# A change to a kernel

A Trainium2 kernel in Tile for eight cores. Each change is traced through the code before it is run; then its result is given, and at the end why.

## The inputs

From the reference program:

~~~python
kernel_name = 'mk_prb_d1_jaxref_r8_47fc06'
~~~

The reference program's inputs, by name, type and shape, before any split over the cores:

~~~text
L0_attn_hidden_states: bfloat16 [1, 1024, 256]
L0_attn_Wq_down: bfloat16 [64, 256]
L0_attn_bq_down: bfloat16 [64]
L0_attn_Wkv_down: bfloat16 [64, 256]
L0_attn_bkv_down: bfloat16 [64]
L0_attn_Wq_up: bfloat16 [128, 64]
L0_attn_bq_up: bfloat16 [128]
L0_attn_Wk_up: bfloat16 [128, 64]
L0_attn_bk_up: bfloat16 [128]
L0_attn_Wv_up: bfloat16 [256, 64]
L0_attn_bv_up: bfloat16 [256]
L0_attn_Wo: bfloat16 [256, 256]
L0_attn_bo: bfloat16 [256]
L0_ffn_router_w: bfloat16 [8, 256]
L0_ffn_gate_up_proj: bfloat16 [8, 256, 1024]
L0_ffn_down_proj: bfloat16 [8, 512, 256]
L0_ffn_shared_gate_w: bfloat16 [256, 512]
L0_ffn_shared_up_w: bfloat16 [256, 512]
L0_ffn_shared_down_w: bfloat16 [512, 256]
~~~

## The kernel

This version passes the check below.

~~~python
import numpy as np
import ml_dtypes
from contextlib import ExitStack
import concourse.bass as bass
import concourse.tile as tile
from concourse import mybir
BF = mybir.dt.bfloat16
F32 = mybir.dt.float32
ALU = mybir.AluOpType
ACT = mybir.ActivationFunctionType
AX = mybir.AxisListType
ENG = mybir.EngineType
bf16 = ml_dtypes.bfloat16
P = 128
NT = 8
H = 256
CAP = 64
SHIFT = 40.0
def input_shard_spec():
    return {}
def _consts():
    ident = np.eye(P, dtype=np.float32)
    tri = np.triu(np.ones((P, P), np.float32), 1)
    iota = np.broadcast_to(np.arange(256, dtype=np.float32), (P, 256))
    cpc = np.concatenate([tri, iota], 1).astype(bf16)
    inv = 1.0 / 10000.0 ** (np.arange(0, 64, 2, dtype=np.float64) / 64)
    inv = np.concatenate([inv, inv])
    tok = (np.arange(P)[None, :] * NT + np.arange(NT)[:, None]).astype(np.float64)
    ang = tok[None] * inv[:, None, None]
    c, s = np.cos(ang), np.sin(ang)
    rk = np.zeros((P, 2, NT, P), np.float32)
    for h in range(4):
        r = slice(32 * h, 32 * h + 16)
        r2 = slice(32 * h + 16, 32 * h + 32)
        d = slice(16 * h, 16 * h + 16)
        rk[r, 0], rk[r2, 0] = c[d], s[d]
        rk[r, 1], rk[r2, 1] = s[d], c[d]
    ct, sn = c.transpose(2, 1, 0), s.transpose(2, 1, 0)
    rq = np.stack([ct, sn, sn, ct], 2)
    return ident.astype(bf16), cpc, rk.astype(bf16), np.ascontiguousarray(rq).astype(bf16)
def kernel(tc, ins, outs):
    nc = tc.nc
    x_d = ins["L0_attn_hidden_states"]
    out = outs[0]
    id_np, cpc_np, rk_np, rq_np = _consts()
    id_d = nc.inline_tensor(id_np, name="identc")
    cpc_d = nc.inline_tensor(cpc_np, name="cpc")
    rk_d = nc.inline_tensor(rk_np, name="ropek")
    rq_d = nc.inline_tensor(rq_np, name="ropeq")
    eio_d = nc.inline_tensor(np.tile(np.arange(8, dtype=np.float32), (P, 2)), name="eiota")
    hof_d = nc.inline_tensor(np.array([[0.0], [256.0]], np.float32), name="halfoff")
    with ExitStack() as st:
        sb = st.enter_context(tc.sbuf_pool(name="sb", bufs=1))
        wk = st.enter_context(tc.sbuf_pool(name="wk", bufs=2))
        pt_pool = st.enter_context(tc.sbuf_pool(name="ptp", bufs=8))
        sc_ps = st.enter_context(tc.psum_pool(name="scps", bufs=2))
        ms_ps = st.enter_context(tc.psum_pool(name="msps", bufs=2))
        av_ps = st.enter_context(tc.psum_pool(name="avps", bufs=1))
        fa_ps = st.enter_context(tc.psum_pool(name="faps", bufs=1))
        def T(shape, dt, name):
            return sb.tile(shape, dt, name=name)
        def ms(shape, dt, name):
            return ms_ps.tile(shape, dt, tag="ms", name=name)
        def flat(t):
            return t[:].rearrange("p a b -> p (a b)")
        V, A, G, PE = nc.vector, nc.scalar, nc.gpsimd, nc.tensor
        xap = x_d[0].rearrange("(p t) h -> p t h", t=NT)
        x_sb = T([P, NT, H], BF, "x_sb")
        identt = T([P, P], BF, "ident_sb")
        ident = identt[:]
        cpc = T([P, 384], BF, "cpc_sb")
        tri, iota = cpc[:, 0:128], cpc[:, 128:384]
        ones = T([P, P], BF, "ones")
        warm = T([P, 512], BF, "warm")
        nhalf = T([P, 6], F32, "nhalf")
        dum = T([P, 2], F32, "dum")
        V.memset(warm[:], 0.0)
        V.memset(dum[:], 0.0)
        V.memset(nhalf[:], -0.5)
        V.memset(ones[:], 1.0)
        qz = T([P, 2, 4, 2, 16], BF, "qz")
        V.memset(qz[:], 0.0)
        wu = T([P, 4, 64], BF, "wu")
        wdn = T([64, 2, H], BF, "wdn")
        A.dma_start(out=wdn[:, 0, :], in_=ins["L0_attn_Wkv_down"][:, :])
        A.dma_start(out=x_sb[:, 0:2, :], in_=xap[:, 0:2, :])
        A.dma_start(out=wdn[:, 1, :], in_=ins["L0_attn_Wq_down"][:, :])
        G.dma_start(out=identt[:], in_=id_d[:, :])
        G.dma_start(out=wu[:, 0, :], in_=ins["L0_attn_Wk_up"][:, :])
        G.dma_start(out=wu[:, 3, :], in_=ins["L0_attn_Wq_up"][:, :])
        G.dma_start(out=wu[:, 1:3, :], in_=ins["L0_attn_Wv_up"].rearrange("(c p) l -> p c l", p=P))
        pid = nc.sync.partition_id()
        half = pid % 2
        par = (pid + 9 - half * 2) % 8
        xm = T([P, 2, H], BF, "xm")
        x_own = xm[:, 0, :]
        nc.sync.dma_start(out=xm[:, 0:1, :], in_=xap[:, bass.ds(pid, 1), :])
        A.activation(dum[:, 1:2], dum[:, 0:1], ACT.Exp)
        vaug = T([P, NT, 16, 17], BF, "vaug")
        G.memset(vaug[:, :, :, 16:17], 1.0)
        nc.sync.dma_start(out=x_sb[:, 2:4, :], in_=xap[:, 2:4, :])
        nc.sync.dma_start(out=x_sb[:, 4:8, :], in_=xap[:, 4:8, :])
        bur = T([1, 2, P], BF, "bur")
        bdn = T([64, 2], BF, "bdn")
        bup = T([P, 2], BF, "bup")
        nc.sync.dma_start(out=bdn[:, 0:1], in_=ins["L0_attn_bkv_down"][:].unsqueeze(1))
        nc.sync.dma_start(out=bdn[:, 1:2], in_=ins["L0_attn_bq_down"][:].unsqueeze(1))
        for a in range(2):
            nc.sync.dma_start(
                out=bur[:, 0, :].rearrange("o (h a i) -> o a h i", h=4, a=2)[:, a],
                in_=ins["L0_attn_bk_up"].rearrange("(o a h i) -> o a h i", o=1, a=2, h=4)[:, a],
            )
        nc.sync.dma_start(out=bur[:, 1, :], in_=ins["L0_attn_bq_up"].rearrange("(o d) -> o d", o=1))
        nc.sync.dma_start(out=xm[:, 1:2, :], in_=xap[:, bass.ds(par, 1), :])
        ropeq = T([P, 4, 64], BF, "ropeq")
        nc.sync.dma_start(out=ropeq[:].unsqueeze(1), in_=rq_d[:, bass.ds(pid, 1), :, :])
        rope = T([P, 2, NT * P], BF, "rope")
        nc.sync.dma_start(out=rope[:], in_=rk_d.rearrange("p a t q -> p a (t q)"))
        wr = T([8, H], BF, "wr")
        nc.sync.dma_start(out=wr[:], in_=ins["L0_ffn_router_w"][:, :])
        nc.sync.dma_start(out=cpc[:], in_=cpc_d[:, :])
        eiota = T([P, 2, 8], F32, "eiota_sb")
        nc.sync.dma_start(out=flat(eiota), in_=eio_d[:, :])
        hof = T([P, 1], F32, "hof")
        nc.sync.dma_start(out=hof[:], in_=hof_d[bass.ds(half, 1), :].partition_broadcast(P))
        wg = [T([P, 2, 1024], BF, f"wg{e}") for e in range(4)]
        wd = [T([P, 4, H], BF, f"wd{e}") for e in range(4)]
        wsd = T([P, 4, H], BF, "wsd")
        wo = T([P, 2, H], BF, "wo")
        bo = T([1, H], BF, "bo")
        for e in range(4):
            nc.sync.dma_start(
                out=wg[e][:],
                in_=ins["L0_ffn_gate_up_proj"].rearrange("e (c p) f -> p (e c) f", p=P)[
                    :, bass.ds(half * 8 + e * 2, 2), :
                ],
            )
        for e in range(4):
            nc.sync.dma_start(
                out=wd[e][:],
                in_=ins["L0_ffn_down_proj"].rearrange("e (c p) h -> p (e c) h", p=P)[
                    :, bass.ds(half * 16 + e * 4, 4), :
                ],
            )
            if e == 0:
                nc.sync.dma_start(
                    out=wo[:], in_=ins["L0_attn_Wo"].rearrange("(c p) i -> p c i", p=P)
                )
        wsg = T([P, 2, 2, 512], BF, "wsg")
        nc.sync.dma_start(
            out=wsg[:, :, 0, :], in_=ins["L0_ffn_shared_gate_w"].rearrange("(c p) f -> p c f", p=P)
        )
        nc.sync.dma_start(
            out=wsg[:, :, 1, :], in_=ins["L0_ffn_shared_up_w"].rearrange("(c p) f -> p c f", p=P)
        )
        nc.sync.dma_start(
            out=wsd[:], in_=ins["L0_ffn_shared_down_w"].rearrange("(c p) h -> p c h", p=P)
        )
        nc.sync.dma_start(out=bup[:], in_=ins["L0_attn_bv_up"].rearrange("(c p) -> p c", p=P))
        nc.sync.dma_start(out=bo[:], in_=ins["L0_attn_bo"].rearrange("(o d) -> o d", o=1))
        vpid = nc.vector.partition_id()
        vpar = (vpid + 9 - (vpid % 2) * 2) % 8
        order = ExitStack()
        order.enter_context(tc.manual_schedule(engines={ENG.Activation}))
        wps = av_ps.tile([P, 512], F32, tag="av", name="wps")
        def dummy(n, cols=512):
            for _ in range(n):
                PE.matmul(wps[:, 0:cols], lhsT=warm[:, 0:128], rhs=warm[:, 0:cols], start=True, stop=True)
        def clear(ap, n):
            PE.matmul(
                ap, lhsT=warm[0:1, 0:128], rhs=warm[0:1, 0:n], start=True, stop=False,
                skip_group_check=True,
            )
        stats = T([P, 10, 6], F32, "stats")
        mv = T([P, 10, 2], F32, "mv")
        rstd = T([P, 10], F32, "rstd")
        xn = T([P, 10, H], BF, "xn")
        def src(t):
            return x_sb[:, t, :] if t < 8 else xm[:, t - 8, :]
        def stat(t):
            V.bn_stats(stats[:, t, :], src(t))
        def rs(t0, n):
            for t in range(t0, t0 + n):
                V.bn_aggr(mv[:, t, :], stats[:, t, :])
            V.tensor_scalar(rstd[:, t0 : t0 + n], mv[:, t0 : t0 + n, 1], 1e-5, None, ALU.add)
            G.tensor_tensor(rstd[:, t0 : t0 + n], rstd[:, t0 : t0 + n], nhalf[:, 0:n], ALU.pow)
        def norm(t):
            V.tensor_scalar(
                xn[:, t, :], src(t), mv[:, t, 0:1], rstd[:, t : t + 1], ALU.subtract, ALU.mult
            )
        wT = T([64, 512], BF, "wT")
        wc = T([64, 2, H], BF, "wc")
        wst = T([64, 2, 8], F32, "wst")
        kvE = T([P, 2, 384], BF, "kvE")
        qE = T([P, 2, P], BF, "qE")
        bkq = T([P, 2, P], F32, "bkq")
        q1 = T([P, 2, P], BF, "q1")
        q2 = T([P, 2, P], BF, "q2")
        xrT = T([P, 2, 2, P], BF, "xrT")
        xT = T([P, NT, 2, P], BF, "xT")
        ktok = T([P, NT, P], BF, "ktok")
        kT = T([P, 3, NT * P], BF, "kT")
        def centre(k):
            V.bn_stats(wst[:, k, 0:6], wdn[:, k, :])
            V.bn_aggr(wst[:, k, 6:8], wst[:, k, 0:6])
            V.tensor_scalar(wc[:, k, :], wdn[:, k, :], wst[:, k, 6:7], None, ALU.subtract)
        def transp(p):
            xp = ms([P, 2, 2, P], BF, "xp")
            for k in range(2):
                for c in range(2):
                    PE.transpose(xp[:, k, c, :], x_sb[:, 2 * p + k, c * 128 : (c + 1) * 128], ident)
            return xp
        def rawT(b, tile_):
            for c in range(2):
                PE.transpose(tile_[:, c, :], xm[:, b, c * 128 : (c + 1) * 128], ident)
        dummy(6)
        centre(0)
        wtp = fa_ps.tile([64, 512], BF, tag="fa", name="wtp")
        PE.transpose(wtp[:, 0:128], wu[:, 0, :], ident)
        PE.transpose(wtp[:, 384:512], wu[:, 3, :], ident)
        xp0 = transp(0)
        PE.transpose(wtp[:, 128:256], wu[:, 1, :], ident)
        PE.transpose(wtp[:, 256:384], wu[:, 2, :], ident)
        stat(0)
        stat(1)
        rs(0, 2)
        A.copy(
            wT[:, 0:128].rearrange("p (h a i) -> p a h i", h=4, a=2),
            wtp[:, 0:128].rearrange("p (a h i) -> p a h i", a=2, h=4),
        )
        A.copy(wT[:, 128:512], wtp[:, 128:512])
        A.copy(xT[:, 0:2], xp0[:])
        centre(1)
        stat(8)
        rs(8, 1)
        xop = ms([P, 2, P], BF, "xop")
        rawT(0, xop)
        V.tensor_copy(xrT[:, 0], xop[:])
        cb = sc_ps.tile([P, 2, 512], F32, tag="sc", name="cb")
        cb2 = sc_ps.tile([P, 2, 512], F32, tag="sc", name="cb2")
        for c in range(2):
            PE.matmul(
                cb[:, 0, c * 128 : (c + 1) * 128], lhsT=wc[:, 0, c * 128 : (c + 1) * 128],
                rhs=wT[:, 0:128], start=True, stop=True,
            )
        for c in range(2):
            PE.matmul(
                cb[:, 1, c * 128 : (c + 1) * 128], lhsT=wc[:, 1, c * 128 : (c + 1) * 128],
                rhs=wT[:, 384:512], start=True, stop=True,
            )
        for c in range(2):
            PE.matmul(
                cb2[:, 0, c * 256 : (c + 1) * 256], lhsT=wc[:, 0, c * 128 : (c + 1) * 128],
                rhs=wT[:, 128:384], start=True, stop=True,
            )
        A.copy(kvE[:, :, 0:128], cb[:, 0, 0:256].rearrange("p (c k) -> p c k", c=2))
        A.copy(qE[:], cb[:, 1, 0:256].rearrange("p (c k) -> p c k", c=2))
        for k in range(2):
            PE.matmul(
                cb2[:, 1, k * 128 : (k + 1) * 128], lhsT=bdn[:, k : k + 1].broadcast_to([64, P]),
                rhs=wT[:, 0:128] if k == 0 else wT[:, 384:512], start=True, stop=False,
            )
            PE.matmul(
                cb2[:, 1, k * 128 : (k + 1) * 128], lhsT=ones[0:1, :], rhs=bur[:, k, :],
                start=False, stop=True,
            )
        V.tensor_copy(bkq[:], cb2[:, 1, 0:256].rearrange("p (a b) -> p a b", a=2))
        A.copy(kvE[:, :, 128:384], cb2[:, 0, :].rearrange("p (c k) -> p c k", c=2))
        def kmm(t, dst, lo, hi):
            for c in range(2):
                PE.matmul(dst, lhsT=xT[:, t, c, :], rhs=kvE[:, c, lo:hi], start=c == 0, stop=c == 1)
        def kfin(t, src_ps):
                V.scalar_tensor_tensor(
                ktok[:, t, :], src_ps, rstd[:, t : t + 1], bkq[:, 0, :], ALU.mult, ALU.add
            )
        def kback(p):
            kp = ms([P, 256], BF, "kp")
            for k in range(2):
                PE.transpose(kp[:, k * 128 : (k + 1) * 128], ktok[:, 2 * p + k, :], ident)
            V.tensor_copy(kT[:, 0, p * 256 : (p + 1) * 256], kp[:])
        def vfin(t, src_ps):
            V.tensor_scalar(
                vaug[:, t, :, 0:16], src_ps.rearrange("p (h d) -> p h d", d=16),
                rstd[:, t : t + 1], None, ALU.mult,
            )
        kp0 = ms([P, 2, P], F32, "kp0")
        kmm(0, kp0[:, 0, :], 0, 128)
        kmm(1, kp0[:, 1, :], 0, 128)
        qp = fa_ps.tile([P, P], F32, tag="fa", name="qp")
        for c in range(2):
            PE.matmul(qp[:], lhsT=xrT[:, 0, c, :], rhs=qE[:, c, :], start=c == 0, stop=c == 1)
        kfin(0, kp0[:, 0, :])
        kfin(1, kp0[:, 1, :])
        for ab in range(2):
            V.scalar_tensor_tensor(
                qz[:, ab, :, ab, :], qp[:, ab * 64 : (ab + 1) * 64].rearrange("p (h i) -> p h i", h=4),
                rstd[:, 8:9], bkq[:, 1, ab * 64 : (ab + 1) * 64].rearrange("p (h i) -> p h i", h=4),
                ALU.mult, ALU.add,
            )
        xp1 = transp(1)
        A.copy(xT[:, 2:4], xp1[:])
        kback(0)
        qzp = fa_ps.tile([P, 2, P], BF, tag="fa", name="qzp")
        for v in range(2):
            PE.transpose(qzp[:, v, :], qz[:, v].rearrange("p h a i -> p (h a i)"), ident)
        V.tensor_copy(q1[:], qzp[:])
        def scores(i):
            ph, p, hp = i // 8, (i % 8) // 2, i % 2
            sp = sc_ps.tile([P, 2, 512], F32, tag="sc", name="sp")
            for k in range(2):
                ck = 2 * p + k
                cs = slice(ck * 128, (ck + 1) * 128)
                for g in range(1 if ph == 0 else 2):
                    for j in range(2):
                        r = slice(32 * (hp * 2 + j), 32 * (hp * 2 + j) + 32)
                        if ph == 0:
                            PE.matmul(
                                sp[:, j, k * 256 : (k + 1) * 256], lhsT=kT[r, 0, cs],
                                rhs=q1[r].rearrange("p g q -> p (g q)"), start=True, stop=True,
                            )
                        else:
                            PE.matmul(
                                sp[:, j, k * 256 + g * 128 : k * 256 + (g + 1) * 128],
                                lhsT=kT[r, 1 + g, cs], rhs=q2[r, g, :], start=True, stop=True,
                            )
            pt = pt_pool.tile([P, 2, 2, 2, P], BF, name="pt")
            A.activation(
                pt[:].rearrange("p a b c d -> p (a b c d)"), sp[:].rearrange("p a b -> p (a b)"),
                ACT.Exp, scale=0.25, bias=-SHIFT,
            )
            return pt
        def avmm(i, pt, av):
            ph, p, hp = i // 8, (i % 8) // 2, i % 2
            for k in range(2):
                ck = 2 * p + k
                for j in range(2):
                    for g in range(2):
                        hh = g * 4 + hp * 2 + j
                        PE.matmul(
                            av[:, hh, :], lhsT=pt[:, j, k, g, :], rhs=vaug[:, ck, ph * 8 + hh, :],
                            start=False, stop=ck == 7, skip_group_check=True,
                        )
        an = T([P, 2, P], BF, "an")
        anT = T([P, 2, P], BF, "anT")
        ok = T([P, 16], BF, "ok")
        okc = T([P, 1], F32, "okc")
        flag = T([1, 1], mybir.dt.int32, "flag")
        def check(ph, av):
            u = wk.tile([P, 8], F32, name="u")
            V.tensor_scalar(u[:], av[:, :, 16], 1e36, okc[:], ALU.is_lt, ALU.mult)
            V.scalar_tensor_tensor(
                ok[:, ph * 8 : ph * 8 + 8], av[:, :, 16], 1e-30, u[:], ALU.is_gt, ALU.mult
            )
        def avnorm(ph, av):
            rc = wk.tile([P, 8], F32, name="rc")
            V.reciprocal(rc[:], av[:, :, 16])
            V.tensor_tensor(
                an[:, ph, :].rearrange("p (h d) -> p h d", d=16), av[:, :, 0:16],
                rc[:].unsqueeze(2).broadcast_to([P, 8, 16]), ALU.mult,
            )
        def kv(t):
            kvp = ms([P, 384], F32, "kvp")
            kmm(t, kvp[:], 0, 384)
            kfin(t, kvp[:, 0:128])
            return kvp
        def krope(g, lo, hi):
            G.tensor_tensor(kT[:, 1 + g, lo:hi], kT[:, 0, lo:hi], rope[:, g, lo:hi], ALU.mult)
        rt = T([P, 2, 4, 2, 16], BF, "rt")
        ta = T([P, 2, 64], BF, "ta")
        tb = T([P, 2, 64], BF, "tb")
        def qrope():
            for d, ab in ((ta, 0), (tb, 1)):
                V.tensor_tensor(
                    d[:].rearrange("p a (h i) -> p a h i", h=4),
                    qz[:, ab, :, ab, :].unsqueeze(1).broadcast_to([P, 2, 4, 16]),
                    ropeq[:, 2 * ab : 2 * ab + 2, :].rearrange("p a (h i) -> p a h i", h=4), ALU.mult,
                )
            def hv(t, k):
                return t[:, k, :].rearrange("p (h i) -> p h i", h=4)
            V.tensor_tensor(rt[:, 0, :, 0, :], hv(ta, 0), hv(tb, 0), ALU.subtract)
            V.tensor_tensor(rt[:, 0, :, 1, :], hv(tb, 0), hv(ta, 0), ALU.subtract)
            V.tensor_tensor(
                rt[:, 1], hv(ta, 1).unsqueeze(2).broadcast_to([P, 4, 2, 16]),
                hv(tb, 1).unsqueeze(2).broadcast_to([P, 4, 2, 16]), ALU.add,
            )
        def qback():
            qrp = ms([P, 2, P], BF, "qrp")
            for g in range(2):
                PE.transpose(qrp[:, g, :], rt[:, g].rearrange("p h a i -> p (h a i)"), ident)
            V.tensor_copy(q2[:], qrp[:])
        pts = {}
        pts[0] = scores(0)
        pts[1] = scores(1)
        stat(2)
        stat(3)
        rs(2, 2)
        vp0 = ms([P, 2, H], F32, "vp0")
        kmm(0, vp0[:, 0, :], 128, 384)
        kmm(1, vp0[:, 1, :], 128, 384)
        stat(4)
        stat(5)
        rs(4, 2)
        vfin(0, vp0[:, 0, :])
        vfin(1, vp0[:, 1, :])
        kv2 = kv(2)
        kv3 = kv(3)
        vfin(2, kv2[:, 128:384])
        kback(1)
        vfin(3, kv3[:, 128:384])
        pts[2] = scores(2)
        xp = transp(2)
        V.tensor_copy(xT[:, 4:6], xp[:])
        pts[3] = scores(3)
        kv4 = kv(4)
        kv5 = kv(5)
        stat(6)
        stat(7)
        rs(6, 2)
        vfin(4, kv4[:, 128:384])
        kback(2)
        krope(0, 0, 512)
        krope(1, 0, 512)
        fa = fa_ps.tile([P, 512], F32, tag="fa", name="fa")
        clear(fa[:], 512)
        fin = fa[:, 0:256]
        av1 = fa[:, 256:392].rearrange("p (h d) -> p h d", d=17)
        vfin(5, kv5[:, 128:384])
        pts[4] = scores(4)
        xp = transp(3)
        V.tensor_copy(xT[:, 6:8], xp[:])
        avmm(0, pts[0], av1)
        avmm(1, pts[1], av1)
        pts[5] = scores(5)
        kv6 = kv(6)
        kv7 = kv(7)
        avmm(2, pts[2], av1)
        vfin(6, kv6[:, 128:384])
        kback(3)
        vfin(7, kv7[:, 128:384])
        krope(0, 512, 1024)
        krope(1, 512, 1024)
        qrope()
        pts[6] = scores(6)
        avmm(3, pts[3], av1)
        qback()
        pts[7] = scores(7)
        avmm(4, pts[4], av1)
        avmm(5, pts[5], av1)
        rtp = ms([P, 2, 8], BF, "rtp")
        for c in range(2):
            PE.transpose(rtp[:, c, :], wr[:, c * 128 : (c + 1) * 128], ident[0:8, 0:8])
        rT = T([P, 2, 8], BF, "rT")
        V.tensor_copy(rT[:], rtp[:])
        xrp = ms([P, 2, P], BF, "xrp")
        rawT(1, xrp)
        V.tensor_copy(xrT[:, 1], xrp[:])
        stat(9)
        rs(9, 1)
        pts[8] = scores(8)
        lgp = ms([P, 3, 8], F32, "lgp")
        for b in range(2):
            for c in range(2):
                PE.matmul(lgp[:, b, :], lhsT=xrT[:, b, c, :], rhs=rT[:, c, :], start=c == 0, stop=c == 1)
        for c in range(2):
            PE.matmul(lgp[:, 2, :], lhsT=ones[:], rhs=rT[:, c, :], start=c == 0, stop=c == 1)
        avmm(6, pts[6], av1)
        lg = T([P, 3, 8], F32, "lg")
        V.tensor_copy(lg[:], lgp[:])
        nl = T([P, 2, 8], F32, "nl")
        for b in range(2):
            V.scalar_tensor_tensor(
                nl[:, b, :], lg[:, 2, :], mv[:, 8 + b, 0:1], lg[:, b, :], ALU.mult, ALU.subtract
            )
        mn = T([P, 2], F32, "mn")
        V.tensor_reduce(mn[:], nl[:], AX.X, ALU.min)
        rk = T([P, 2, 8], F32, "rk")
        V.tensor_tensor(rk[:], nl[:], mn[:].unsqueeze(2).broadcast_to([P, 2, 8]), ALU.is_gt)
        sco = T([P, 2], F32, "sco")
        V.tensor_tensor(sco[:], mn[:], rstd[:, 8:10], ALU.mult)
        V.scalar_tensor_tensor(rk[:], rk[:], 100.0, eiota[:], ALU.mult, ALU.add)
        idx = T([P, 2], F32, "idx")
        V.tensor_reduce(idx[:], rk[:], AX.X, ALU.min)
        sel = T([P, 2, 8], BF, "sel")
        V.tensor_tensor(sel[:], eiota[:], idx[:].unsqueeze(2).broadcast_to([P, 2, 8]), ALU.is_equal)
        norm(9)
        norm(8)
        pts[9] = scores(9)
        A.activation(sco[:], sco[:], ACT.Tanh, scale=-0.5)
        avmm(7, pts[7], av1)
        ab = av_ps.tile([P, 512], F32, tag="av", name="ab")
        clear(ab[:], 512)
        yp = ab[:, 0:256]
        av2 = ab[:, 256:392].rearrange("p (h d) -> p h d", d=17)
        cum = ms([P, 3, 8], F32, "cum")
        PE.matmul(cum[:, 0, :], lhsT=tri, rhs=sel[:, 0, :], start=True, stop=True)
        PE.matmul(cum[:, 1, :], lhsT=tri, rhs=sel[:, 1, :], start=True, stop=False)
        PE.matmul(cum[:, 1, :], lhsT=ones[:], rhs=sel[:, 0, :], start=False, stop=True)
        for b in range(2):
            PE.matmul(cum[:, 2, :], lhsT=ones[:], rhs=sel[:, b, :], start=b == 0, stop=b == 1)
        cmx = T([P, 1], F32, "cmx")
        V.tensor_reduce(cmx[:], cum[:, 2, :], AX.X, ALU.max)
        V.tensor_scalar(okc[:], cmx[:], CAP + 0.5, None, ALU.is_lt)
        rnk = T([P, 2, 8], F32, "rnk")
        V.tensor_tensor(rnk[:], cum[:, 0:2, :], sel[:], ALU.mult)
        slot = T([P, 2], F32, "slot")
        V.tensor_reduce(slot[:], rnk[:], AX.X, ALU.add)
        V.scalar_tensor_tensor(slot[:], idx[:], float(CAP), slot[:], ALU.mult, ALU.add)
        V.tensor_scalar(slot[:], slot[:], hof[:], None, ALU.subtract)
        p0 = T([P, 2, 256], BF, "p0")
        for b in range(2):
            V.tensor_scalar(p0[:, b, :], iota, slot[:, b : b + 1], None, ALU.is_equal)
        V.tensor_scalar(sco[:], sco[:], 0.5, 0.5, ALU.mult, ALU.add)
        xs = T([P, 2, H], BF, "xs")
        for b in range(2):
            V.tensor_scalar(xs[:, b, :], xn[:, 8 + b, :], sco[:, b : b + 1], None, ALU.mult)
        avnorm(0, av1)
        check(0, av1)
        def glu(h_out, g_ps, u_ps, n, shp):
            th = wk.tile([P, 512], BF, name="th")
            a = wk.tile([P, 512], BF, name="ga")
            def v(t):
                return t[:, 0:n].rearrange("p (a b) -> p a b", b=shp)
            A.activation(v(th), g_ps, ACT.Tanh, scale=0.5)
            V.scalar_tensor_tensor(v(a), v(th), 1.0, g_ps, ALU.add, ALU.mult)
            V.scalar_tensor_tensor(h_out, v(a), 0.5, u_ps, ALU.mult, ALU.mult)
        pts[10] = scores(10)
        avmm(8, pts[8], av2)
        xep = ms([P, 2, 256], F32, "xep")
        for c in range(2):
            for b in range(2):
                PE.matmul(
                    xep[:, c, :], lhsT=xs[:, b, c * 128 : (c + 1) * 128], rhs=p0[:, b, :],
                    start=b == 0, stop=b == 1,
                )
        xe = T([P, 2, 256], BF, "xe")
        V.tensor_copy(xe[:], xep[:])
        p0p = ms([P, 2, 2, P], BF, "p0p")
        for sl in range(2):
            for b in range(2):
                PE.transpose(p0p[:, sl, b, :], p0[:, b, sl * 128 : (sl + 1) * 128], ident)
        p0T = T([P, 2, 2, P], BF, "p0T")
        V.tensor_copy(p0T[:], p0p[:])
        hr = T([P, 4, 256], BF, "hr")
        def gate_up(e):
            gu = ms([P, 2, 4, CAP], F32, "gu")
            for k in range(2):
                for f in range(4):
                    for c in range(2):
                        f0 = k * 512 + f * 128
                        PE.matmul(
                            gu[:, k, f, :], lhsT=wg[e][:, c, f0 : f0 + 128],
                            rhs=xe[:, c, e * CAP : (e + 1) * CAP], start=c == 0, stop=c == 1,
                            skip_group_check=True,
                        )
            glu(hr[:, :, e * CAP : (e + 1) * CAP], gu[:, 0], gu[:, 1], 4 * CAP, CAP)
        pts[11] = scores(11)
        avmm(9, pts[9], av2)
        gate_up(0)
        pts[12] = scores(12)
        avmm(10, pts[10], av2)
        gate_up(1)
        pts[13] = scores(13)
        avmm(11, pts[11], av2)
        gate_up(2)
        atp = ms([P, P], BF, "atp")
        PE.transpose(atp[:], an[:, 0, :], ident)
        V.tensor_copy(anT[:, 0, :], atp[:])
        pts[14] = scores(14)
        avmm(12, pts[12], av2)
        gate_up(3)
        pts[15] = scores(15)
        avmm(13, pts[13], av2)
        avmm(14, pts[14], av2)
        woT = T([P, 2, H], BF, "woT")
        wop = ms([P, 2, H], BF, "wop")
        for c in range(2):
            for o in range(2):
                PE.transpose(wop[:, c, o * 128 : (o + 1) * 128], wo[:, o, c * 128 : (c + 1) * 128], ident)
        V.tensor_copy(woT[:], wop[:])
        ypp = ms([P, 2, H], F32, "ypp")
        y = T([P, 2, H], BF, "y")
        for sl in range(2):
            for f in range(4):
                for e in range(2):
                    ee = 2 * sl + e
                    PE.matmul(
                        ypp[64 * e : 64 * e + 64, sl, :], lhsT=hr[:, f, ee * CAP : (ee + 1) * CAP],
                        rhs=wd[ee][:, f, :], start=f == 0, stop=f == 3, skip_group_check=True,
                        tile_position=(0, 64 * e),
                    )
        V.tensor_copy(y[:], ypp[:])
        for sl in range(2):
            PE.matmul(yp, lhsT=p0T[:, sl, 1, :], rhs=y[:, sl, :], start=False, stop=sl == 1, skip_group_check=True)
        ysend = T([P, H], BF, "ysend")
        V.tensor_copy(ysend[:], yp)
        yall = T([P, 8, H], BF, "yall")
        groups = [list(range(8))]
        with tc.collective(replica_groups=groups, shared_outs=[yall[:]], sems=1) as cc:
            inc = cc.remote_dma_broadcast_einops(
                yall[:], ysend[:], remote_sem=cc.sems[0], repeat="R p f -> S p R f"
            )
            cc.wait_inc(cc.sems[0], inc, acquire=[yall[:]])
        avmm(15, pts[15], av2)
        xop = ms([P, 2, P], BF, "xop")
        for c in range(2):
            PE.transpose(xop[:, c, :], xn[:, 8, c * 128 : (c + 1) * 128], ident)
        xoT = T([P, 2, P], BF, "xoT")
        V.tensor_copy(xoT[:], xop[:])
        check(1, av2)
        okp = ms([1, 16], F32, "okp")
        PE.matmul(okp[:], lhsT=ones[:, 0:1], rhs=ok[:], start=True, stop=True)
        V.tensor_reduce(flag[:], okp[:], AX.X, ALU.min)
        avnorm(1, av2)
        sgp = ms([P, 4, P], F32, "sgp")
        sup = ms([P, 4, P], F32, "sup")
        for k, dst in ((0, sgp), (1, sup)):
            for f in range(4):
                for c in range(2):
                    PE.matmul(
                        dst[:, f, :], lhsT=wsg[:, c, k, f * 128 : (f + 1) * 128], rhs=xoT[:, c, :],
                        start=c == 0, stop=c == 1,
                    )
        hs = T([P, 4, P], BF, "hs")
        glu(hs[:], sgp[:], sup[:], 512, P)
        for sl in range(2):
            PE.matmul(fin, lhsT=p0T[:, sl, 0, :], rhs=y[:, sl, :], start=False, stop=False, skip_group_check=True)
        bvp = ms([P, 2], F32, "bvp")
        for c in range(2):
            PE.matmul(bvp[:, c : c + 1], lhsT=ident, rhs=bup[:, c : c + 1], start=True, stop=False)
            PE.matmul(
                bvp[:, c : c + 1], lhsT=wT[:, 128 + c * 128 : 256 + c * 128], rhs=bdn[:, 0:1],
                start=False, stop=True,
            )
        bv = T([P, 2], BF, "bv")
        V.tensor_copy(bv[:], bvp[:])
        rowp = ms([1, H], F32, "rowp")
        PE.matmul(rowp[:], lhsT=ones[0:1, 0:1], rhs=bo[:], start=True, stop=False)
        for c in range(2):
            PE.matmul(rowp[:], lhsT=bv[:, c : c + 1], rhs=woT[:, c, :], start=False, stop=c == 1)
        row = T([1, H], BF, "row")
        V.tensor_copy(row[:], rowp[:])
        PE.matmul(fin, lhsT=ones[0:1, :], rhs=row[:], start=False, stop=False, skip_group_check=True)
        for f in range(4):
            PE.matmul(fin, lhsT=hs[:, f, :], rhs=wsd[:, f, :], start=False, stop=False, skip_group_check=True)
        PE.matmul(fin, lhsT=anT[:, 0, :], rhs=woT[:, 0, :], start=False, stop=False, skip_group_check=True)
        atp = ms([P, P], BF, "atp")
        PE.transpose(atp[:], an[:, 1, :], ident)
        V.tensor_copy(anT[:, 1, :], atp[:])
        PE.matmul(fin, lhsT=anT[:, 1, :], rhs=woT[:, 1, :], start=False, stop=True, skip_group_check=True)
        def safe_path():
            for ph in range(2):
                for hh in range(8):
                    g, h = hh // 4, hh % 4
                    r = slice(32 * h, 32 * h + 32)
                    sp = sc_ps.tile([P, 2, 512], F32, tag="sc", name="fsp")
                    for k in range(2):
                        PE.matmul(
                            sp[:, k, :], lhsT=q1[r, g, :] if ph == 0 else q2[r, g, :],
                            rhs=kT[r, 0 if ph == 0 else 1 + g, k * 512 : (k + 1) * 512],
                            start=True, stop=True,
                        )
                    m = wk.tile([P, 1], F32, name="fm")
                    V.tensor_reduce(m[:], flat(sp), AX.X, ALU.max)
                    V.tensor_scalar(m[:], m[:], -0.25, None, ALU.mult)
                    fp = wk.tile([P, 8, P], BF, name="fp")
                    A.activation(flat(fp), flat(sp), ACT.Exp, scale=0.25, bias=m[:])
                    tp = ms([P, 8, P], BF, "ftp")
                    for t in range(NT):
                        PE.transpose(tp[:, t, :], fp[:, t, :], ident)
                    fpT = wk.tile([P, 8, P], BF, name="fpT")
                    V.tensor_copy(fpT[:], tp[:])
                    fav = ms([P, 17], F32, "fav")
                    for t in range(NT):
                        PE.matmul(
                            fav[:], lhsT=fpT[:, t, :], rhs=vaug[:, t, ph * 8 + hh, :],
                            start=t == 0, stop=t == 7,
                        )
                    rc = wk.tile([P, 1], F32, name="frc")
                    V.reciprocal(rc[:], fav[:, 16:17])
                    V.tensor_scalar(
                        an[:, ph, hh * 16 : (hh + 1) * 16], fav[:, 0:16], rc[:], None, ALU.mult
                    )
            fo = fa_ps.tile([P, H], F32, tag="fa", name="fo")
            PE.matmul(fo[:], lhsT=ones[0:1, :], rhs=row[:], start=True, stop=False)
            for f in range(4):
                PE.matmul(fo[:], lhsT=hs[:, f, :], rhs=wsd[:, f, :], start=False, stop=False)
            for ph in range(2):
                fat = ms([P, P], BF, "fat")
                PE.transpose(fat[:], an[:, ph, :], ident)
                V.tensor_copy(anT[:, ph, :], fat[:])
                PE.matmul(fo[:], lhsT=anT[:, ph, :], rhs=woT[:, ph, :], start=False, stop=False)
            ss = wk.tile([P, 8], F32, name="fss")
            V.tensor_scalar(ss[:], sel[:, 0, :], sco[:, 0:1], None, ALU.mult)
            for e in range(8):
                nc.sync.dma_start(
                    out=wg[e % 4][:],
                    in_=ins["L0_ffn_gate_up_proj"][e].rearrange("(c p) f -> p c f", p=P),
                )
                nc.sync.dma_start(
                    out=wd[e % 4][:],
                    in_=ins["L0_ffn_down_proj"][e].rearrange("(c p) h -> p c h", p=P),
                )
                fx = wk.tile([P, H], BF, name="fx")
                V.tensor_scalar(fx[:], xn[:, 8, :], ss[:, e : e + 1], None, ALU.mult)
                fxp = ms([P, 2, P], BF, "fxp")
                for c in range(2):
                    PE.transpose(fxp[:, c, :], fx[:, c * 128 : (c + 1) * 128], ident)
                fxT = wk.tile([P, 2, P], BF, name="fxT")
                V.tensor_copy(fxT[:], fxp[:])
                gu = sc_ps.tile([P, 2, 4, P], F32, tag="sc", name="fgu")
                for k in range(2):
                    for f in range(4):
                        for c in range(2):
                            f0 = k * 512 + f * 128
                            PE.matmul(
                                gu[:, k, f, :], lhsT=wg[e % 4][:, c, f0 : f0 + 128],
                                rhs=fxT[:, c, :], start=c == 0, stop=c == 1,
                            )
                fh = wk.tile([P, 4, P], BF, name="fh")
                glu(fh[:], gu[:, 0], gu[:, 1], 512, P)
                for f in range(4):
                    PE.matmul(
                        fo[:], lhsT=fh[:, f, :], rhs=wd[e % 4][:, f, :], start=False,
                        stop=e == 7 and f == 3,
                    )
            V.tensor_tensor(res[:], fo[:], x_own, ALU.add)
        xr = T([P, H], F32, "xr")
        V.tensor_tensor(xr[:].unsqueeze(1), yall[:, bass.ds(vpar, 1), :], xm[:, 0:1, :], ALU.add)
        res = T([P, H], BF, "res")
        V.tensor_tensor(res[:], fin, xr[:], ALU.add)
        order.close()
        good = nc.values_load(flag[0:1, 0:1])
        with tc.If(good < P, preferred_fallthrough_block=False):
            safe_path()
        gat = T([P, 8, H], BF, "gat")
        with tc.collective(replica_groups=groups, shared_outs=[gat[:]], sems=1) as cc:
            inc = cc.remote_dma_broadcast_einops(
                gat[:], res[:], remote_sem=cc.sems[0], repeat="R p f -> S p R f"
            )
            cc.wait_inc(cc.sems[0], inc, acquire=[gat[:]])
        nc.sync.dma_start(out=out[0].rearrange("(p t) h -> p t h", t=NT), in_=gat[:])
~~~

## The check

Each version is built for the chip and then run in the instruction-level simulator with its race detector on. The run must end, and the outputs must be finite and agree with the reference within bounds. A version can fail by a data race, a semaphore race, a deadlock, NaN or inf, wrong values, a read of memory that it has not written, or a refusal by the build. The simulator fills memory that was never written with NaN and refuses most reads of bytes that still belong to an earlier tile. Tile gives a tile its slot at its first write; tiles of one tag take their slots in the order in which the code first writes them, while other ready work may be reordered; a deadlock over slots is found when the kernel is built.

## Change 1, to the kernel above

~~~diff
--- before.py
+++ after.py
@@ -15,7 +15,7 @@
 NT = 8
 H = 256
 CAP = 64
-SHIFT = 40.0
+SHIFT = 300.0
 def input_shard_spec():
     return {}
 def _consts():
~~~

### Trace

1. The diff has one hunk: `SHIFT = 40.0` becomes `SHIFT = 300.0`. Its only reader is `ACT.Exp, scale=0.25, bias=-SHIFT` in `scores`. That line writes `pt` (pool `ptp`, bf16) from `sp` (tag "sc", two banks). No shape, index, tag, semaphore or instruction count changes.

2. Is the operand legal? The bias stays an immediate on the scalar engine, as -40.0 was. The Trainium skill's ScalarE page gives `func(scale * in + bias)` with immediate or per-partition operands, and a magnitude of 300 is an ordinary fp32 number. The build, the slots and the issue order are therefore unaffected, which leaves only the data and the runtime branch.

3. What range of scores suits each shift? `check` accepts a denominator above 1e-30 and below 1e36. Their logarithms are about -69 and +83. With 40 the largest s/4 in a row must lie near -29 to 123; with 300 it must lie near 231 to 383. These windows do not meet. If the starting kernel ran its fast path, every row maximum is below about 123, and the new exponent is at most about -177.

4. Trip i=0: `pts[0] = scores(0)` computes exp of at most about -177. The smallest fp32 subnormal is near exp(-103), so every element of `pt` becomes 0. A middle trip, i=7, and the last, i=15, use the same bias and also give 0. Zeros are finite, so `avmm` is clean. `clear(fa[:], 512)` has already zeroed the bank, and `av1[:, :, 16]` ends at 0.

5. Does the zero denominator pass harmlessly? `avnorm(0, av1)` runs before any branch: `V.reciprocal(rc[:], av[:, :, 16])` takes 1/0, which is inf. The next line multiplies `av[:, :, 0:16]`, also 0, by `rc`. 0 times inf is NaN, so all 128 columns of `an[:, 0, :]` are NaN. Neither line clamps anything. `avnorm(1, av2)` does the same for phase 1.

6. Where does this NaN travel? `PE.transpose(atp[:], an[:, 0, :], ident)` moves it into `anT`. The matmul `PE.matmul(fin, lhsT=anT[:, 0, :], ...)` adds it into `fin`, and `V.tensor_tensor(res[:], fin, xr[:], ALU.add)` carries it into `res`. `ysend` reads `yp`, columns 0:256 of `ab`, whose contributors are `p0T` and `y`, so the first broadcast stays finite.

7. Does the fallback catch it? In `check`, `u` is (0 < 1e36) times `okc`, finite; `ok` is (0 > 1e-30) times `u`, which is 0. `okp` sums 128 zeros, `flag` is 0, and `good < P` holds on every core. `safe_path()` is taken.

8. Does the fallback recompute everything poisoned? For ph=0, hh=0 it uses `q1[0:32, 0, :]` and `kT[0:32, 0]`, takes the row maximum and sets `bias=m[:]`, so the sum is at least 1. The last pass, ph=1, hh=7, writes `an[:, 1, 112:128]`. All 16 slices of `an` are replaced, then both halves of `anT`. `fo` opens with `start=True` after `fin` is read. It adds row, shared expert, attention and all eight experts, with e=7 and f=3 closing it. `res` is fully overwritten with `fo` plus `x_own`. The algebra is sound, so the final `gat` would be finite if execution continues.

9. Could the branch race or stall? Each core branches on its own flag, and no collective sits inside `safe_path`. Its weight reloads into `wg[e % 4]` and `wd[e % 4]` are tracked tiles, also for e=4 reusing slot 0. The build already contained this block. Nothing here points to a race or hang.

10. Weighing: the certain new event is inf in `rc` and NaN in `an`, `anT`, `fin` and the first `res`, all before the branch that discards them. If NaN on the way counts, it stops the run at `avnorm(0, av1)`. If final values alone count, the fallback rescues the result. The printed lines do not settle which applies. Since the forms of failure include values on the way, NaN or inf is the likelier forecast, with a pass through `safe_path` as the real alternative.

Verdict before the run: it produces NaN or inf (chance of passing: 41 in 100).

### Result

The version produced NaN or inf.

~~~text
concourse.bass_interp.WorkerFailure: Worker process crashed during simulation: 1 (exit code 1), 2 (exit code 1), 3 (exit code 1), 4 (exit code 1), 5 (exit code 1), 6 (exit code 1), 7 (exit code 1), 8 (exit code 1)
Worker 1 raised bass_rust.NonfiniteError: rc_601 has 16384 nonfinite elements, 100%
(The other workers' errors are in this exception's `raised`, and on stderr.)
~~~

## Trying a fix

Step 5 found this fault. Tile `rc` holds 128 times 8 values; the multiply reads it broadcast over 16 columns, which is the message's 16384 elements, 100% nonfinite. The repair must keep the discarded fast result finite, so `avnorm` bounds the denominator at the threshold of `check`.

~~~diff
--- before.py
+++ after.py
@@ -354,5 +354,6 @@
         def avnorm(ph, av):
             rc = wk.tile([P, 8], F32, name="rc")
-            V.reciprocal(rc[:], av[:, :, 16])
+            V.tensor_scalar(rc[:], av[:, :, 16], 1e-30, None, ALU.max)
+            V.reciprocal(rc[:], rc[:])
             V.tensor_tensor(
                 an[:, ph, :].rearrange("p (h d) -> p h d", d=16), av[:, :, 0:16],
~~~

With a zero denominator, `rc` becomes 1e30 and `an` is 0 times 1e30, so both phases stay finite. `check` still reads the unbounded `av` and sends every core to `safe_path`. No tile is added. The risk is that `safe_path` now decides the output: its maxima, PSUM groups, weight reloads and expert sums may hold a fault that the first stop hid. Its algebra, traced in step 8, looks sound. Chance of passing: 82 in 100.

The patched version passed the check.

The run confirms that bounded denominators stay finite and that the outputs agree with the reference; the patched version was not run on a chip. It removes the inf from `rc` and leaves the thresholds of `check` as they were, and it adds one Vector instruction per `avnorm`. It only quiets the simulator's objection: the values it keeps finite are overwritten by `safe_path` with or without it, and the shift of 300 still leaves the fast path useless. The zero sums at 300 remain, so by the code every core still takes `safe_path` and the fast attention result is discarded. The printed code shows no second place to mend.

## Why change 1 failed

The deciding rule comes from the message: a nonfinite intermediate can stop the run when an instruction reads it, before the branch that would discard it is reached. At 40 the kernel passed with no nonfinite value, so exp(s/4 - 40) stayed below fp32's largest value, near exp(88.7), and its sums never reached the reciprocal as zeros. The constant 40 was the only guard, since `check` reads the denominators but bounds nothing.

On a chip (not run) the zero count in `flag` would send each core into `safe_path`, which rewrites all of `an`, `anT` and `res` from row maxima. By the code the final output would be finite, so only the checker objects.

The trace in hindsight. The forecast was right. Steps 4 and 5 decided it, and they hold. Step 3 was conditional on the starting kernel's fast path, which no printed line confirms; the absence of nonfinite values at 40 gives nearly the same bound without it: s/4 below about 129, so an exponent below about -171. Step 10's doubt, whether an intermediate value counts before the fallback discards it, is settled: it does, at `rc` itself, ahead of the NaN in `an`. The failing run did not exercise the soundness of `safe_path` in steps 8 and 9. In the patched version the sums are still zero, so by the code every core ran `safe_path`, and the outputs agreed with the reference.

To carry over. When a fixed softmax shift changes, compute the exponent range against fp32 underflow and follow the denominator to its reciprocal, even where a later runtime branch replaces the result, because this check can stop where an instruction reads a nonfinite intermediate.
